# A change to a kernel

A Trainium2 kernel in raw Bass. Each change is traced through the code before it is run; then its result is given, and at the end why.

## The inputs

The reference program's inputs, by name, type and shape:

~~~text
x: float32 [16, 56, 128]
ctx_1024: float32 [16, 1500, 128]
L0_attn_Wqk_t: float32 [128, 128]
L0_attn_Wv_t: float32 [128, 128]
L0_attn_Wo_t: float32 [128, 128]
L0_attn_tau_t: float32 [16, 1, 1]
L0_attn_Wqk_c: float32 [128, 128]
L0_attn_Wv_c: float32 [128, 128]
L0_attn_Wo_c: float32 [128, 128]
L0_attn_tau_c: float32 [8, 1, 1]
L0_attn_ln1_w: float32 [128]
L0_attn_ln1_b: float32 [128]
L0_attn_ln2_w: float32 [128]
L0_attn_ln2_b: float32 [128]
L0_attn_gamma1: float32 [128]
L0_attn_gamma2: float32 [128]
L0_xattn_wq: float32 [128, 128]
L0_xattn_bq: float32 [128]
L0_xattn_wk: float32 [128, 128]
L0_xattn_bk: float32 [128]
L0_xattn_wv: float32 [128, 128]
L0_xattn_bv: float32 [128]
L0_xattn_wo: float32 [128, 128]
L0_xattn_bo: float32 [128]
L0_ffn_gate_w: float32 [8, 128]
L0_ffn_wg: float32 [8, 512, 128]
L0_ffn_wu: float32 [8, 512, 128]
L0_ffn_wd: float32 [8, 128, 512]
~~~

## The kernel

This version passes the check below. Parts that the changes do not touch are left out, as marked.

~~~python
from contextlib import ExitStack
import numpy as np
import concourse.bass as bass
from concourse import mybir
F32 = mybir.dt.float32
F32R = mybir.dt.float32r
ALU = mybir.AluOpType
ACT = mybir.ActivationFunctionType
AX = mybir.AxisListType
B, N, D, S = 16, 56, 128, 1500
H, DH = 16, 8
CH, CD = 8, 16
E, I = 8, 512
EPS = 1e-5
PAIRS = B // 2
PITCH = 64
HQ = H * N
HALF = HQ // 2
KT, KR = 12, S // 12
KC = 3
# ... lines 21 to 24 left out
GH = 4
GROUPS = H // GH
SHIFT_ROW = 3 * GH * DH
# ... lines 28 to 30 left out
MATS = ["Wqk_t", "Wv_t", "Wo_t", "Wqk_c", "Wv_c", "Wo_c", "wq", "wk", "wv", "wo0", "wo1", "wo2", "wo3"]
ROWS = ["gamma1", "gamma2", "bv", "bo"]
COLS = ["ln1_w", "ln1_b", "ln2_w", "ln2_b", "bq", "bk", "tau_t", "tau_c"]
class Steps:
    def __init__(self, engine, sem):
        self.engine, self.sem, self.n = engine, sem, 0
    def mark(self, instruction):
        instruction.then_inc(self.sem, 1)
        self.n += 1
    def wait(self):
        self.engine.wait_ge(self.sem, self.n)
    def again(self, engine):
        self.engine = engine
        return self
def shape_constants():
    row = np.arange(128)
    ident = np.eye(128)
    head = (row[:, None] // DH == np.arange(H)[None, :]) * 1.0
# ... lines 49 to 51 left out
    before = np.broadcast_to((np.arange(E)[None, :] < np.arange(E)[:, None]) * 1.0, (128, E, E)).reshape(128, -1)
# ... lines 53 to 60 left out
def build(nc, x_in, ctx_in, mats_in, rows_in, cols_in, gate_in, consts_in, const_at, wgu_in, wd_in, out):
    ctx = ExitStack()
    with ctx:
        def sb(name, shape, dt=F32):
            return ctx.enter_context(nc.sbuf_tensor(name, shape, dt))
        def sem(name):
            return ctx.enter_context(nc.semaphore(name))
        PS = ctx.enter_context(nc.psum_tensor("PS", [128, 8, 512], F32))
        X = sb("X", [128, PAIRS, D])
# ... lines 70 to 72 left out
        gate = sb("gate", [128, E])
        consts = sb("consts", [128, consts_in.shape[1]])
        MAT = {n: mats[:, k, :] for k, n in enumerate(MATS)}
        ROW = {n: rows[:, k, :] for k, n in enumerate(ROWS)}
        COL = {n: cols[:, k:k + 1] for k, n in enumerate(COLS)}
        C = {n: consts[:, a:a + w] for n, (a, w) in const_at.items()}
        stats = sb("stats", [128, PAIRS, 6])
# ... lines 80 to 85 stand in the diff
        x_loaded = sem("x_loaded")
        consts_loaded = sem("consts_loaded")
        weights_loaded = sem("weights_loaded")
        dve_steps = sem("dve_steps")
        moments_ready = sem("moments_ready")
# ... lines 91 to 96 stand in the diff
                                               ALU.subtract, ALU.mult)
# ... lines 98 to 121 stand in the diff
                body(2 * i + 1, 1, i)
                body(2 * i + 2, 0, i + 1)
            for n in range(count - 3, count):
                body(n, n % 2, n // 2)
        def exists(n, count):
            return not isinstance(n, int) or n < count
        def later(n, first):
            return not isinstance(n, int) or n >= first
# ... lines 130 to 138 left out
        k_ready = sem("k_ready")
# ... lines 140 to 144 left out
        STACK_DMAS = 3 * GROUPS
        pv_done = sem("pv_done")
        cleared = sem("cleared")
        MISC = PS[:, 7, :]
        SPARE = PS[:, 6, :]
# ... lines 150 to 152 left out
        def project_keys(pe, b, j, u, c, bank=MISC):
            if c == 0:
                pe.wait_ge(ctx_loaded[j], 16 * (u + 1))
            nc.tensor.matmul(bank[:, 0:KW], MAT["wk"], ctxT[:, j, KW * c:KW * c + KW], start=True, stop=True
                             ).then_inc(k_projected, 1)
        def project_values(pe, b, j, u, c, bank=MISC):
            if c == 0:
                pe.wait_ge(ctx_loaded[j], 16 * (u + 1))
            for t in range(4):
                k0 = KR * (4 * c + t)
# ... lines 163 to 173 stand in the diff
            act.wait_ge(k_projected, KC * b + c + 1)
            k = slice(KW * c, KW * c + KW)
            if c == 0 and later(b, 2):
                act.wait_ge(stack_loaded[j], 16 * STACK_DMAS * u)
                act.wait_ge(max_scored, QT7 * KC * (b - 1))
            nc.scalar.activation(k_hi[:, j, k], bank[:, 0:KW], ACT.Identity, bias=COL["bk"]).then_inc(k_hi_ready, 1)
            nc.scalar.activation(k_full[:, k], bank[:, 0:KW], ACT.Identity, bias=COL["bk"]).then_inc(k_ready, 1)
        def split_keys(pool, b, j, u):
            if later(b, 2):
                pool.wait_ge(stack_loaded[j], 16 * STACK_DMAS * u)
            for c in range(KC):
                pool.wait_ge(k_ready, KC * b + c + 1)
                k = slice(KW * c, KW * c + KW)
                nc.gpsimd.tensor_tensor(k_lo[:, j, k], k_full[:, k], k_hi[:, j, k].bitcast(F32), ALU.subtract
                                        ).then_inc(k_lo_ready, 1)
        def read_values(dve, b, j, c, bank=MISC):
            dve.wait_ge(v_projected, KC * b + c + 1)
            if c == 0 and later(b, 2):
                dve.wait_ge(pv_done, KT * (b - 1))
            nc.vector.tensor_tensor(
# ... lines 194 to 196 left out
                .broadcast_to([KR, 4, H // 2, 2 * DH]), ALU.add).then_inc(v_ready, 1)
# ... lines 198 to 202 left out
        with s1:
# ... lines 204 to 276 left out
            with nc.Block() as block:
# ... lines 278 to 288 left out
                def _(pool):
# ... lines 290 to 297 left out
                    def blocks(p, j):
                        if later(p, 2):
                            pool.wait_ge(logits_done, p - 1)
                        if later(p, 2):
                            for e in range(2):
                                nc.gpsimd.tensor_tensor(by_head(q_block[:, j, e, :]), batch_block(scaled, p, e),
                                                        QUARTER_MASK, ALU.mult)
                        for e in range(2):
                            last = nc.gpsimd.tensor_tensor(by_head(q_square[:, j, e, :]), batch_block(squared, p, e),
                                                           QUARTER_MASK, ALU.mult)
                        last.then_inc(blocks_pool, 1)
# ... lines 309 to 325 left out
                    nc.gpsimd.memset(gram_left[PITCH // 2:PITCH, :, :], 0.0).then_inc(left_filled, 1)
# ... lines 327 to 331 left out
                def _(act):
                    act.wait_ge(eps_added, 1)
                    nc.scalar.activation(gsum[:, 0:1], minus_half[:, 0:1], ACT.Exp)
                    act.wait_ge(consts_loaded, 48)
                    for c in range(2):
                        act.wait_ge(y_turned, c + 1)
                        nc.scalar.activation(T[:, c * 512:(c + 1) * 512], PS[:, c, :], ACT.Identity,
                                             bias=COL["ln1_b"], scale=COL["ln1_w"]).then_inc(y_copied, 1)
                    for c in range(2):
                        act.wait_ge(qk_projected, c + 1)
                        nc.scalar.copy(qkT[:, c * 512:(c + 1) * 512], PS[:, 6 + c, :]).then_inc(qk_read, 1)
# ... lines 343 to 353 left out
                    for k in range(4):
                        last = nc.scalar.activation(wo_quarter[:, k, :], wo_scaled[:, 0, :], ACT.Copy,
                                                    scale=C["quarter"][:, k:k + 1])
# ... lines 357 to 378 left out
                    for c in range(2):
                        act.wait_ge(y_turned, c + 3)
                        once = PS[:, c, :].rearrange("p (b n) -> p b n", n=PITCH).unsqueeze(2)
                        nc.scalar.activation(T2[:, 8 * c:8 * c + 8, :, :], once.broadcast_to([128, B // 2, 2, PITCH]),
                                             ACT.Identity, bias=COL["ln2_b"], scale=COL["ln2_w"]).then_inc(y_copied, 1)
# ... lines 384 to 395 left out
                    for c in range(2):
                        act.wait_ge(vc_projected, c + 1)
                        nc.scalar.copy(qkT[:, c * 512:(c + 1) * 512], PS[:, 6 + c, :]).then_inc(vc_ready, 1)
                    for c in range(2):
                        act.wait_ge(gram_shift, c + 1)
                        part = attn[:, 8 * c:8 * c + 8, :]
                        nc.scalar.activation(part, part, ACT.Exp, scale=-1.0).then_inc(gram_exp, 1)
# ... lines 403 to 408 left out
                def _(dve):
# ... lines 410 to 412 left out
                    take_moments(step, X)
                    dve.wait_ge(rstd_ready, 1)
                    normed(Y, X, rstd, y_ready)
# ... lines 416 to 421 stand in the diff
                                            ).then_inc(coef_ready, 1)
                    dve.wait_ge(coef_ready, 1)
                    def scale_tokens(c):
                        part = slice(c * 512, (c + 1) * 512)
                        dve.wait_ge(qk_read, c + 1)
                        nc.vector.scalar_tensor_tensor(squared[:, part], qkT[:, part], coef[:, 1:2], qkT[:, part],
# ... lines 428 to 431 left out
                    def blocks(p, j):
                        for e in range(2):
                            last = nc.vector.tensor_tensor(by_head(q_block[:, j, e, :]), batch_block(scaled, p, e),
                                                           QUARTER_MASK, ALU.mult)
                        last.then_inc(blocks_dve, 1)
# ... lines 437 to 450 left out
                    def normalise(p, j):
                        dve.wait_ge(exp_ready, p + 1)
                        tile = by_head(probs[:, p % PROBS, :])
                        nc.vector.tensor_reduce(out=row_sum[:, j, :], in_=tile, axis=AX.X, op=ALU.add).then_inc(sum_done, 1)
# ... lines 455 to 483 left out
                    dve.wait_ge(out1_added, PAIRS)
# ... lines 485 to 498 left out
                    for c in range(2):
                        part, least = attn[:, 8 * c:8 * c + 8, :], gmin[:, 8 * c:8 * c + 8]
# ... lines 501 to 504 left out
                        step.wait()
                        step.mark(nc.vector.tensor_reduce(out=least, in_=part, axis=AX.X, op=ALU.min))
                        step.wait()
                        nc.vector.tensor_tensor(part, part, least.unsqueeze(2).broadcast_to(half_of), ALU.subtract
                                                ).then_inc(gram_shift, 1)
                    for c in range(2):
                        part, total = attn[:, 8 * c:8 * c + 8, :], gsum[:, 8 * c:8 * c + 8]
                        dve.wait_ge(gram_exp, c + 1)
                        step.mark(nc.vector.tensor_reduce(out=total, in_=part, axis=AX.X, op=ALU.add))
                        step.wait()
                        step.mark(nc.vector.reciprocal(total, total))
                        step.wait()
# ... lines 517 to 529 left out
                def _(pe):
                    def turn_tokens(number):
                        for c in range(2):
                            pe.wait_ge(y_ready, 2 * number + c + 1)
                            for p in range(4):
                                last = nc.tensor.transpose(PS[:, c, 128 * p:128 * p + 128], Y[:, 4 * c + p, :], C["ident"])
# ... lines 536 to 617 left out
                        turn_probs(p, 1)
                        if p >= 1:
                            project_heads(p - 1)
# ... lines 621 to 627 stand in the diff
                        twice = T2[:, b, :, :].rearrange("p a n -> p (a n)")
                        mm = nc.tensor.matmul(PS[:, 2 + b // 4, 128 * (b % 4):128 * (b % 4) + 128], twice, MAT["Wqk_c"],
                                              start=True, stop=True)
                        if b % 4 == 3:
                            mm.then_inc(qkc_projected, 1)
                    pe.wait_ge(k_ready, KC)
# ... lines 634 to 686 left out
        with s2:
# ... lines 688 to 707 left out
            def bank_turns():
                bank_of, uses = {}, 0
                for t in range(KT):
                    first, second, third = max_chunks(t)
# ... lines 712 to 719 left out
                return bank_of
            BANK_OF = bank_turns()
# ... lines 722 to 728 stand in the diff
            Y2 = q_all[:, :].rearrange("p (a d) -> p a d", a=PAIRS)
            q_hi = sb2("q_hi", [128, B * PITCH], F32R)
            k_stack = sb2("k_stack", [SHIFT_ROW + 1, 2, GROUPS, S], F32R)
            q_block_hi = sb2("q_block_hi", [128, 2, HQ], F32R)
            q_copies = sb2("q_copies", [SHIFT_ROW, GROUPS, B, N], F32R)
            q_stack = sb2("q_stack", [128, 2, HQ], F32R)
            chunk_max = sb2("chunk_max", [128, QT7, KC])
            P = sb2("P", [KR, RING, HQ])
            ones_row = P[:, :, :].rearrange("p a n -> p (a n)")[0:1, 0:S]
            neg_rows = sb2("neg_rows", [HALF_ROWS, 2, 2, 128], F32R)
# ... lines 739 to 751 stand in the diff
            rows_ready = sem("rows_ready")
            shift_loaded = [sem("shift_loaded_0"), sem("shift_loaded_1")]
            max_taken = sem("max_taken")
# ... lines 755 to 758 left out
            den_done = sem("den_done")
            den_inverted = sem("den_inverted")
# ... lines 761 to 766 stand in the diff
            with nc.Block() as block:
                @block.sync
                def _(sp):
                    def load_stack(b, j):
                        if isinstance(b, int) and b < 2:
                            sp.wait_ge(k_lo_ready, KC * (b + 1))
                        else:
                            sp.wait_ge(s_done, KT * (b - 1))
                        for q, part in enumerate((k_hi, k_lo, k_hi)):
# ... lines 776 to 804 stand in the diff
                            load_shift(b + 1, 1 - j, 0)
                        if exists(b + 3, B):
                            sp.wait_ge(v_projected, KC * (b + 2))
                            load_ctx(sp, b + 3, 1 - j)
                        if exists(b + 1, B):
                            load_shift(b + 1, 1 - j, 1)
                    pipelined(sp, period, B)
                    for e in range(2):
                        load_gate_up(sp, e, e)
# ... lines 814 to 822 stand in the diff
                                                q.broadcast_to([128, H, N]),
                                                C["head"].unsqueeze(2).broadcast_to([128, H, N]), ALU.mult
                                                ).then_inc(q_blocks, 1)
                    def stack_queries(b, j):
                        lay = [SHIFT_ROW, GROUPS, GH, N]
                        own = C["quarter"][0:SHIFT_ROW, :].unsqueeze(1).unsqueeze(3).broadcast_to(lay)
                        nc.gpsimd.tensor_tensor(
# ... lines 830 to 840 stand in the diff
                                pool.wait_ge(s_done, KT * b)
                            stack_queries(b + 1, 1 - j)
                        if exists(b + 2, B):
# ... lines 844 to 857 stand in the diff
                        act.wait_ge(max_turned, 2 * b + a + 1)
                        r = slice(0, HALF_TILES[a].stop - HALF_TILES[a].start)
                        nc.scalar.mul(neg_rows[r, j, a, :], turn_bank(b, a)[r, 0:128], -1.0).then_inc(rows_ready, 1)
                    def exps(b, t):
                        act.wait_ge(s_done, KT * b + t + 1)
                        if later(b, 1) or t >= RING:
                            act.wait_ge(pv_done, KT * b + t - RING + 1)
                        nc.scalar.activation(P[:, t % RING, :].rearrange("p (a n) -> p a n", a=2),
                                             PS[0:KR, 2 * (t % 2):2 * (t % 2) + 2, 0:HALF], ACT.Exp).then_inc(p_ready, 1)
                    def copy_sums(b):
                        act.wait_ge(pv_done, KT * (b + 1))
                        act.wait_ge(o_scaled, b + 1)
                        nc.scalar.copy(heads_sum[:, :], OSUM).then_inc(o_copied, 1)
                    for a in range(2):
                        negate_rows(0, 0, 0, a)
                    def period(b, j, u):
                        for t in range(KT):
# ... lines 875 to 880 left out
                            if t == SUMS_SLOT and later(b, 1):
                                copy_sums(b - 1)
                    pipelined(act, period, B)
                    copy_sums(B - 1)
# ... lines 885 to 904 stand in the diff
                                                in_=PS[:, max_bank(b, n), 0:KW], axis=AX.X, op=ALU.max
                                                ).then_inc(max_taken, 1)
                    def join_max(b, a):
                        tiles = HALF_TILES[a]
                        dve.wait_ge(max_taken, QT7 * KC * b + tiles.stop * KC)
                        if later(b, 1):
                            dve.wait_ge(max_turned, 2 * b)
                        nc.vector.tensor_reduce(out=max_turn[:, a, 0:tiles.stop - tiles.start], in_=chunk_max[:, tiles, :],
                                                axis=AX.X, op=ALU.max).then_inc(max_ready, 1)
# ... lines 914 to 923 left out
                    def scale_heads(b):
                        dve.wait_ge(den_inverted, 2 * b + 2)
                        nc.vector.tensor_tensor(heads_out2[:, :], heads_out2[:, :], heads_sum[:, :], ALU.mult
                                                ).then_inc(o_scaled, 1)
                    def residual(b, j, u):
                        dve.wait_ge(out_done, b + 1)
                        r = slice(PITCH * j, PITCH * j + N)
                        nc.vector.tensor_tensor(X[r, bass.ds(u, 1), :], X[r, bass.ds(u, 1), :],
                                                OUT2[r, :].unsqueeze(1), ALU.add).then_inc(x2_ready, 1)
                    take_chunks(0, 0, range(QT7 * KC))
                    take_chunks(1, 1, range(AHEAD))
                    def period(b, j, u):
                        for t in range(KT):
                            first, second, third = max_chunks(t)
# ... lines 938 to 956 left out
                    scale_heads(B - 1)
                    residual(B - 1, 1, PAIRS - 1)
# ... lines 959 to 974 stand in the diff
                            pe.wait_ge(*last_use[index])
# ... lines 976 to 990 stand in the diff
                    def turn_max(b, a):
                        pe.wait_ge(max_ready, 2 * b + a + 1)
                        if later(b, 1):
                            take_bank(BANK_OF["turn", a], (rows_ready, 2 * b + a + 1))
                        elif a == 1:
                            pe.wait_ge(rows_ready, 1)
                        nc.tensor.transpose(turn_bank(b, a)[:, 0:128], max_turn[:, a, :], C["ident"]).then_inc(max_turned, 1)
                    def scores(b, j, u, t):
                        if t == 0:
                            pe.wait_ge(stack_loaded[j], 16 * STACK_DMAS * (u + 1))
# ... lines 1001 to 1004 left out
                        if t == KT - 1 and exists(b + 2, B):
                            pe.wait_ge(k_lo_ready, KC * (b + 3))
# ... lines 1007 to 1013 left out
                    def weigh(b, j, t):
                        pe.wait_ge(p_ready, KT * b + t + 1)
                        if t == 0:
                            if later(b, 1):
                                pe.wait_ge(den_inverted, 2 * b)
                            pe.wait_ge(v_ready, KC * (b + 1))
# ... lines 1020 to 1031 left out
                    def project_out(b, j):
                        pe.wait_ge(o_scaled, b + 2)
                        take_bank(BANK_OF["out", 0], (x2_ready, b + 1))
                        for n in range(4):
                            last = nc.tensor.matmul(OUT2[PITCH * j:PITCH * j + N, :], heads_out2[:, N * n:N * n + N],
                                                    MAT[f"wo{n}"], start=(n == 0), stop=(n == 3))
# ... lines 1038 to 1043 stand in the diff
                    for index in TURNING_BANKS:
                        last_use[index] = (max_taken, QT7 * KC)
# ... lines 1046 to 1052 stand in the diff
                                last_use[BANK_OF["max", n]] = (max_taken, QT7 * KC * (b + 1) + n + 1)
                        for t in range(KT):
                            first, second, third = max_chunks(t)
# ... lines 1056 to 1096 left out
        with s3:
            UNITS = 2 * IT
            Y3 = sb3("Y3", [128, PAIRS, D])
# ... lines 1100 to 1115 left out
            y3_ready = sem("y3_ready")
# ... lines 1117 to 1150 left out
            with nc.Block() as block:
                @block.sync
                def _(sp):
                    sp.wait_ge(y3_ready, 2)
                    for b, n, tile, row, size in moves:
                        r0 = PITCH * (b % 2) + n
                        sp.dma_start(X3[row:row + size, tile, :], X[r0:r0 + size, b // 2, :]).then_inc(moved, 16)
                    def period(e, j, u):
                        if not isinstance(e, int) or e + 1 < E:
                            if later(e, 1):
                                sp.wait_ge(y3_ready, 2)
                                sp.wait_ge(w_split, e)
                                load_gate_up(sp, e + 1, 1 - j)
                                sp.wait_ge(y3_ready, 2)
# ... lines 1165 to 1170 left out
                @block.gpsimd
                def _(pool):
                    def split(e, j):
# ... lines 1174 to 1180 stand in the diff
                            split(e + 1, 1 - j)
                    experts(pool, period)
                @block.scalar
                def _(act):
                    def round_weights(e, j, u):
                        if later(e, 2):
                            act.wait_ge(up_done, UNITS * (e - 1))
                        act.wait_ge(gate_up_loaded[j], 16 * (u + 1))
                        nc.scalar.copy(w_hi[:, j, :], w_gate_up[:, j, :]).then_inc(w_rounded, 1)
                    act.wait_ge(x2_ready, B)
                    round_weights(0, 0, 0)
                    for c in range(2):
                        act.wait_ge(y3_turned, c + 1)
                        rows_, part = slice(c * HALF, (c + 1) * HALF), PS[:, c, :].rearrange("p (b n) -> p b n", n=PITCH)
# ... lines 1195 to 1197 left out
                    def period(e, j, u):
                        for k in range(UNITS):
# ... lines 1200 to 1207 left out
                            if k == 1 and (not isinstance(e, int) or e + 1 < E):
                                round_weights(e + 1, 1 - j, u if j == 0 else u + 1)
                    experts(act, period)
                @block.vector
# ... lines 1212 to 1218 stand in the diff
                        nc.vector.tensor_tensor(T_lo[:, part], T3[:, part], T_hi[:, part].bitcast(F32), ALU.subtract
                                                ).then_inc(*((summed, FREE_BANKS) if c == 0 else (t_split, 1)))
                    def route(k):
                        all_pairs = [128, TT, E, E]
                        if k == 0:
# ... lines 1224 to 1226 left out
                            step.wait()
# ... lines 1228 to 1232 left out
                        if k == 1:
                            step.wait()
# ... lines 1235 to 1239 left out
                        if k == 2:
                            step.wait()
                            step.mark(nc.vector.tensor_tensor(beats[:, :, :, :], beats[:, :, :, :], ties[:, :, :, :], ALU.add))
                        if k == 3:
                            step.wait()
                            step.mark(nc.vector.tensor_reduce(out=rank[:, :, :], in_=beats[:, :, :, :], axis=AX.X, op=ALU.add))
                        if k == 5:
                            step.wait()
# ... lines 1248 to 1250 left out
                            step.wait()
                            step.mark(nc.vector.tensor_reduce(out=weight_sum[:, :], in_=weight[:, :, :], axis=AX.X, op=ALU.add))
                        if k == 6:
                            step.wait()
                            step.mark(nc.vector.reciprocal(weight_sum[:, :], weight_sum[:, :]))
                        if k == 7:
                            step.wait()
                            step.mark(nc.vector.tensor_tensor(weight[:, :, :], weight[:, :, :],
                                                              weight_sum[:, :].unsqueeze(2).broadcast_to([128, TT, E]), ALU.mult))
                            step.wait()
# ... lines 1261 to 1274 left out
                    def period(e, j, u):
                        for k in range(UNITS):
# ... lines 1277 to 1279 left out
                            nc.vector.tensor_tensor(
                                hidden[:, j, t, c * HALF:(c + 1) * HALF], gated[:, k % 2, :], PS[:, 2 + k % 2, 0:HALF],
                                ALU.mult).then_inc(hidden_ready, 1)
# ... lines 1283 to 1290 left out
                def _(pe):
                    for c in range(2):
                        pe.wait_ge(y3_ready, c + 1)
                        for p in range(4):
                            last = nc.tensor.transpose(PS[:, c, 128 * p:128 * p + 128], Y3[:, 4 * c + p, :], C["ident"])
# ... lines 1296 to 1373 left out
~~~

## The check

Each version is built for the chip and then run in the instruction-level simulator with its race detector on. The run must end, and the outputs must be finite and agree with the reference within bounds. A version can fail by a data race, a semaphore race, a deadlock, NaN or inf, wrong values, a read of memory that it has not written, or a refusal by the build. The simulator fills memory that was never written with NaN and refuses most reads of bytes that still belong to an earlier tile.

## Change 1, to the kernel above

~~~diff
--- before.py
+++ after.py
@@ -80,6 +80,8 @@
         moments = sb("moments", [128, PAIRS, 2])
         rstd = sb("rstd", [128, PAIRS])
         rstd_once = sb("rstd_once", [128, PAIRS])
+        mean_shift = sb("mean_shift", [128, PAIRS])
+        bq_scaled = sb("bq_scaled", [128, 1])
         minus_half = sb("minus_half", [128, PAIRS])
         T = sb("T", [128, PAIRS * 128])
         Tb = T[:, :].rearrange("p (b n) -> p b n", n=PITCH)
@@ -91,6 +93,14 @@
         eps_added = sem("eps_added")
         rstd_ready = sem("rstd_ready")
         steps_of = {}
+        def take_stats(src, pairs):
+            for p in pairs:
+                last = nc.vector.bn_stats(out=stats[:, p, :], in_=src[:, p, :])
+            return last
+        def join_stats(pairs):
+            for p in pairs:
+                last = nc.vector.bn_aggr(out=moments[:, p, :], in_=stats[:, p, :])
+            last.then_inc(moments_ready, 1)
         def normed(dst, src, scale, ready):
             for p in range(PAIRS):
                 last = nc.vector.tensor_scalar(dst[:, p, :], src[:, p, :], moments[:, p, 0:1], scale[:, p:p + 1],
@@ -98,24 +108,21 @@
                 if p % (PAIRS // 2) == PAIRS // 2 - 1:
                     last.then_inc(ready, 1)
         def take_moments(step, src):
-            for p in range(PAIRS):
-                last = nc.vector.bn_stats(out=stats[:, p, :], in_=src[:, p, :])
-            step.mark(last)
+            step.mark(take_stats(src, range(PAIRS)))
             step.wait()
-            for p in range(PAIRS):
-                last = nc.vector.bn_aggr(out=moments[:, p, :], in_=stats[:, p, :])
-            last.then_inc(moments_ready, 1)
+            join_stats(range(PAIRS))
         def layernorm(dve, step, number, src, dst, ready):
             take_moments(step, src)
             dve.wait_ge(rstd_ready, number + 1)
             normed(dst, src, rstd, ready)
-        def power(pool, number, dst, factor, added):
-            nc.gpsimd.tensor_scalar(dst[:, :], moments[:, :, 1], factor, added, ALU.mult, ALU.add).then_inc(eps_added, 1)
+        def power(pool, number, dst, factor, added, pairs=slice(0, PAIRS)):
+            nc.gpsimd.tensor_scalar(dst[:, pairs], moments[:, pairs, 1], factor, added, ALU.mult, ALU.add
+                                    ).then_inc(eps_added, 1)
             pool.wait_ge(eps_added, number + 2)
-            nc.gpsimd.tensor_tensor(dst[:, :], dst[:, :], minus_half[:, :], ALU.pow).then_inc(rstd_ready, 1)
-        def layernorm_power(pool, number):
+            nc.gpsimd.tensor_tensor(dst[:, pairs], dst[:, pairs], minus_half[:, pairs], ALU.pow).then_inc(rstd_ready, 1)
+        def layernorm_power(pool, number, pairs=slice(0, PAIRS)):
             pool.wait_ge(moments_ready, number)
-            power(pool, number, rstd, 1.0, EPS)
+            power(pool, number, rstd, 1.0, EPS, pairs)
         def pipelined(engine, body, count):
             body(0, 0, 0)
             with engine.Fori(0, (count - 4) // 2) as i:
@@ -163,11 +170,11 @@
                 last = nc.tensor.matmul(bank[0:KR, 128 * t:128 * t + 128], ctxT[:, j, k0:k0 + KR], MAT["wv"],
                                         start=True, stop=True)
             last.then_inc(v_projected, 1)
-        def first_keys(pe, b):
+        def first_keys(pe):
             for c in range(KC):
                 if c > 0:
-                    pe.wait_ge(k_ready, KC * b + c)
-                project_keys(pe, b, b, 0, c)
+                    pe.wait_ge(k_ready, c)
+                project_keys(pe, 0, 0, 0, c)
         def read_keys(act, b, j, u, c, bank=MISC):
             if later(b, 1):
                 act.wait_ge(k_lo_ready, KC * (b - 1) + c + 1)
@@ -416,6 +423,7 @@
                     dve.wait_ge(rstd_ready, 2)
                     normed(Z, X, rstd_once, z_ready)
                     dve.wait_ge(consts_loaded, 48)
+                    nc.vector.tensor_scalar(bq_scaled[:, :], COL["bq"], DH ** -0.5, None, ALU.mult)
                     nc.vector.tensor_scalar(coef[:, 0:1], COL["tau_t"], 2.0 / DH ** 0.5, None, ALU.mult)
                     nc.vector.tensor_scalar(coef[:, 1:2], COL["tau_t"], -1.0 / DH ** 0.5, None, ALU.mult)
                     nc.vector.tensor_scalar(coef[:, 2:3], COL["tau_c"], -2.0 / N ** 0.5, None, ALU.mult
@@ -621,7 +629,7 @@
                     attend(PAIRS - 1)
                     project_heads(PAIRS - 1)
                     pe.wait_ge(out1_added, PAIRS)
-                    first_keys(pe, 0)
+                    first_keys(pe)
                     turn_tokens(1)
                     pe.wait_ge(y_copied, 4)
                     for b in range(B):
@@ -722,7 +730,7 @@
             def bank(name, n):
                 return PS[:, BANK_OF[name, n], :]
             def max_bank(b, n):
-                return BANK_OF["max", n] if later(b, 1) else (n + 4) % 6
+                return BANK_OF["max", n] if later(b, 1) else 2 + n % 4
             def turn_bank(b, a):
                 return bank("turn", a) if later(b, 1) else MISC
             q_all = sb2("q_all", [128, B * PITCH])
@@ -739,13 +747,20 @@
             heads_sum = sb2("heads_sum", [128, 4 * N])
             heads_out2 = sb2("heads_out2", [128, 4 * N])
             y2_ready = sem("y2_ready")
+            shift_negated = sem("shift_negated")
+            y2_rest = sem("y2_rest")
             y2_turned = sem("y2_turned")
             y2_copied = sem("y2_copied")
             q_projected = sem("q_projected")
-            q_split = sem("q_split")
+            q_scaled = sem("q_scaled")
+            q_rounded = sem("q_rounded")
+            q_first = sem("q_first")
+            q_rest = sem("q_rest")
+            first_blocks = sem("first_blocks")
             ones_ready = sem("ones_ready")
             ones_loaded = sem("ones_loaded")
             q_blocks = sem("q_blocks")
+            first_copies_loaded = sem("first_copies_loaded")
             copies_loaded = sem("copies_loaded")
             q_stacked = sem("q_stacked")
             max_turned = sem("max_turned")
@@ -761,6 +776,9 @@
             o_scaled = sem("o_scaled")
             out_done = sem("out_done")
             x2_ready = sem("x2_ready")
+            TURN_REST, PROJECT_REST = 8, 12
+            FIRST_KEY_BANKS = [MISC, SPARE, MISC]
+            REST = [slice(2 * PITCH, 8 * PITCH), slice(8 * PITCH, B * PITCH)]
             OSUM = PS[:, 6, 0:4 * N]
             DEN = PS[:, 6, 4 * N:8 * N]
             OUT2 = bank("out", 0)[:, 0:D]
@@ -776,29 +794,29 @@
                             for g in range(GROUPS):
                                 sp.dma_start(k_stack[32 * q:32 * q + 32, j, g, :].bitcast(F32),
                                              part[32 * g:32 * g + 32, j, :].bitcast(F32)).then_inc(stack_loaded[j], 16)
-                    def load_copies():
-                        sp.wait_ge(q_split, 2)
+                    def load_copies(batches, loaded):
                         for q, part in enumerate((q_hi[:, :].bitcast(F32), q_hi[:, :].bitcast(F32), q_all[:, :])):
                             for g in range(GROUPS):
-                                sp.dma_start(q_copies[32 * q:32 * q + 32, g, :, :].bitcast(F32),
+                                sp.dma_start(q_copies[32 * q:32 * q + 32, g, batches, :].bitcast(F32),
                                              part[32 * g:32 * g + 32].rearrange("p (b n) -> p b n", n=PITCH)
-                                             [:, :, 0:N]).then_inc(copies_loaded, 16)
+                                             [:, batches, 0:N]).then_inc(loaded, 16)
                     def load_shift(b, j, a):
                         sp.wait_ge(rows_ready, 2 * b + a + 1)
                         for r, t in enumerate(range(HALF_TILES[a].start, HALF_TILES[a].stop)):
                             sp.dma_start(q_stack[SHIFT_ROW:SHIFT_ROW + 1, j, 128 * t:128 * t + 128].bitcast(F32),
                                          neg_rows[r:r + 1, j, a, :].bitcast(F32)).then_inc(shift_loaded[j], 16)
                     load_stack(0, 0)
+                    sp.wait_ge(q_first, 1)
+                    load_copies(slice(0, 2), first_copies_loaded)
                     sp.wait_ge(ones_ready, 1)
-                    for j in range(2):
-                        for g in range(GROUPS):
-                            sp.dma_start(k_stack[SHIFT_ROW:SHIFT_ROW + 1, j, g, :].bitcast(F32), ones_row
-                                         ).then_inc(ones_loaded, 16)
-                    load_copies()
+                    sp.dma_start(k_stack[SHIFT_ROW:SHIFT_ROW + 1, :, :, :].rearrange("p j g k -> p (j g) k").bitcast(F32),
+                                 ones_row.unsqueeze(1).broadcast_to([1, 2 * GROUPS, S])).then_inc(ones_loaded, 16)
+                    for a in range(2):
+                        load_shift(0, 0, a)
                     sp.wait_ge(v_projected, KC)
                     load_ctx(sp, 2, 0)
-                    for a in range(2):
-                        load_shift(0, 0, a)
+                    sp.wait_ge(q_rest, 1)
+                    load_copies(slice(2, B), copies_loaded)
                     def period(b, j, u):
                         if exists(b + 1, B):
                             load_stack(b + 1, 1 - j)
@@ -814,9 +832,17 @@
                         load_down(sp, e, e)
                 @block.gpsimd
                 def _(pool):
+                    layernorm_power(pool, 3, slice(0, 1))
+                    pool.wait_ge(rstd_ready, 4)
                     nc.gpsimd.memset(ones_row, 1.0).then_inc(ones_ready, 1)
-                    layernorm_power(pool, 3)
-                    split_keys(pool, 1, 1, 0)
+                    pool.wait_ge(ones_ready, 1)
+                    layernorm_power(pool, 4, slice(1, PAIRS))
+                    pool.wait_ge(rstd_ready, 5)
+                    nc.gpsimd.tensor_tensor(mean_shift[:, 1:PAIRS], moments[:, 1:PAIRS, 0], rstd[:, 1:PAIRS], ALU.mult
+                                            ).then_inc(shift_negated, 1)
+                    pool.wait_ge(shift_negated, 1)
+                    nc.gpsimd.tensor_scalar(mean_shift[:, 1:PAIRS], mean_shift[:, 1:PAIRS], -1.0, None, ALU.mult
+                                            ).then_inc(shift_negated, 1)
                     def blocks(b, j):
                         q = q_hi[:, :].bitcast(F32).rearrange("p (b n) -> p b n", n=PITCH)[:, bass.ds(b, 1), 0:N]
                         nc.gpsimd.tensor_tensor(q_block_hi[:, j, :].rearrange("p (h n) -> p h n", h=H),
@@ -830,11 +856,17 @@
                             q_stack[0:SHIFT_ROW, j, :].rearrange("p (g h n) -> p g h n", g=GROUPS, h=GH),
                             q_copies[:, :, bass.ds(b, 1), :].bitcast(F32).broadcast_to(lay), own, ALU.mult
                             ).then_inc(q_stacked, 1)
-                    pool.wait_ge(q_split, 1)
-                    blocks(0, 0)
+                    pool.wait_ge(q_first, 1)
                     blocks(1, 1)
-                    pool.wait_ge(copies_loaded, 16 * STACK_DMAS)
+                    split_keys(pool, 1, 1, 0)
+                    pool.wait_ge(q_rounded, 2)
+                    rest = slice(2 * PITCH, B * PITCH)
+                    nc.gpsimd.tensor_tensor(q_all[:, rest], q_all[:, rest], q_hi[:, rest].bitcast(F32), ALU.subtract
+                                            ).then_inc(q_rest, 1)
+                    pool.wait_ge(first_copies_loaded, 16 * STACK_DMAS)
                     stack_queries(0, 0)
+                    nc.gpsimd.tensor_tensor(X[:, :, :], X[:, :, :], ROW["bo"].unsqueeze(1).broadcast_to([128, PAIRS, D]),
+                                            ALU.add).then_inc(o_scaled, 1)
                     def period(b, j, u):
                         if exists(b + 1, B):
                             if later(b, 1):
@@ -844,14 +876,32 @@
                             pool.wait_ge(max_scored, QT7 * KC * (b + 1))
                             blocks(b + 2, j)
                             split_keys(pool, b + 2, j, u + 1)
+                        if isinstance(b, int) and b == 0:
+                            pool.wait_ge(copies_loaded, 16 * STACK_DMAS)
                     pipelined(pool, period, B)
                 @block.scalar
                 def _(act):
-                    for c in range(KC):
-                        read_keys(act, 1, 1, 0, c)
-                    for c in range(2):
+                    def copy_y2(c, dst, src):
                         act.wait_ge(y2_turned, c + 1)
-                        nc.scalar.copy(T[:, c * 512:(c + 1) * 512], PS[:, c, :]).then_inc(y2_copied, 1)
+                        nc.scalar.copy(dst, src).then_inc(y2_copied, 1)
+                    read_keys(act, 1, 1, 0, 0, FIRST_KEY_BANKS[0])
+                    copy_y2(0, T[:, 0:2 * PITCH], PS[:, 1, 0:2 * PITCH])
+                    for c in range(1, KC):
+                        read_keys(act, 1, 1, 0, c, FIRST_KEY_BANKS[c])
+                    act.wait_ge(shift_negated, 2)
+                    for p in range(1, PAIRS):
+                        last = nc.scalar.activation(Y2[:, p, :], X[:, p, :], ACT.Identity, bias=mean_shift[:, p:p + 1],
+                                                    scale=rstd[:, p:p + 1])
+                        if p in (3, PAIRS - 1):
+                            last.then_inc(y2_rest, 1)
+                    for c, part in enumerate(REST):
+                        copy_y2(c + 1, T[:, part], PS[:, 6:8, :].rearrange("p a n -> p (a n)")[:, part])
+                    for c, part in enumerate(REST):
+                        act.wait_ge(q_projected, c + 2)
+                        nc.scalar.activation(q_all[:, part], PS[:, 0:2, :].rearrange("p a n -> p (a n)")[:, part],
+                                             ACT.Identity, bias=bq_scaled[:, :], scale=DH ** -0.5).then_inc(q_scaled, 1)
+                        act.wait_ge(q_scaled, c + 1)
+                        nc.scalar.copy(q_hi[:, part], q_all[:, part]).then_inc(q_rounded, 1)
                     def negate_rows(b, j, u, a):
                         if a == 0 and later(b, 2):
                             act.wait_ge(shift_loaded[j], 16 * QT7 * u)
@@ -885,20 +935,32 @@
                 @block.vector
                 def _(dve):
                     step = steps_of["dve"].again(dve)
-                    layernorm(dve, step, 3, X, Y2, y2_ready)
-                    dve.wait_ge(y2_ready, 2)
-                    nc.vector.tensor_tensor(X[:, :, :], X[:, :, :], ROW["bo"].unsqueeze(1).broadcast_to([128, PAIRS, D]),
-                                            ALU.add).then_inc(o_scaled, 1)
-                    projected = PS[:, 2:4, :].rearrange("p a n -> p (a n)")
-                    for c, part in enumerate((slice(0, 2 * PITCH), slice(2 * PITCH, B * PITCH))):
-                        dve.wait_ge(q_projected, c + 1)
-                        step.mark(nc.vector.tensor_scalar(q_all[:, part], projected[:, part], COL["bq"], DH ** -0.5,
-                                                          ALU.add, ALU.mult))
-                        step.wait()
-                        step.mark(nc.vector.tensor_copy(q_hi[:, part], q_all[:, part]))
-                        step.wait()
-                        nc.vector.tensor_tensor(q_all[:, part], q_all[:, part], q_hi[:, part].bitcast(F32), ALU.subtract
-                                                ).then_inc(q_split, 1)
+                    step.mark(take_stats(X, range(1)))
+                    step.wait()
+                    join_stats(range(1))
+                    take_stats(X, range(1, 4))
+                    dve.wait_ge(rstd_ready, 4)
+                    nc.vector.tensor_scalar(Y2[:, 0, :], X[:, 0, :], moments[:, 0, 0:1], rstd[:, 0:1], ALU.subtract, ALU.mult
+                                            ).then_inc(y2_ready, 1)
+                    step.mark(take_stats(X, range(4, PAIRS)))
+                    step.wait()
+                    join_stats(range(1, PAIRS))
+                    first = slice(0, 2 * PITCH)
+                    dve.wait_ge(q_projected, 1)
+                    step.mark(nc.vector.tensor_scalar(q_all[:, first], PS[:, 0, first], COL["bq"], DH ** -0.5,
+                                                      ALU.add, ALU.mult))
+                    step.wait()
+                    step.mark(nc.vector.tensor_copy(q_hi[:, first], q_all[:, first]))
+                    step.wait()
+                    for a in range(2):
+                        heads = slice(H // 2 * a, H // 2 * a + H // 2)
+                        lay = [128, H // 2, N]
+                        nc.vector.tensor_tensor(q_block_hi[:, 0, HALF * a:HALF * a + HALF].rearrange("p (h n) -> p h n", n=N),
+                                                q_hi[:, 0:N].bitcast(F32).unsqueeze(1).broadcast_to(lay),
+                                                C["head"][:, heads].unsqueeze(2).broadcast_to(lay), ALU.mult
+                                                ).then_inc(first_blocks, 1)
+                    nc.vector.tensor_tensor(q_all[:, first], q_all[:, first], q_hi[:, first].bitcast(F32), ALU.subtract
+                                            ).then_inc(q_first, 1)
                     def take_max(b, j, n):
                         dve.wait_ge(max_scored, QT7 * KC * b + n + 1)
                         nc.vector.tensor_reduce(out=chunk_max[:, n // KC, n % KC:n % KC + 1],
@@ -959,16 +1021,30 @@
                 @block.tensor
                 def _(pe):
                     pe.wait_ge(v_ready, KC)
-                    first_keys(pe, 1)
-                    for c in range(2):
-                        pe.wait_ge(y2_ready, c + 1)
-                        for p in range(4):
-                            last = nc.tensor.transpose(PS[:, c, 128 * p:128 * p + 128], Y2[:, 4 * c + p, :], C["ident"])
-                        last.then_inc(y2_turned, 1)
-                    for c in range(2):
-                        pe.wait_ge(y2_copied, c + 1)
-                        nc.tensor.matmul(PS[:, 2 + c, :], MAT["wq"], T[:, c * 512:(c + 1) * 512], start=True, stop=True
-                                         ).then_inc(q_projected, 1)
+                    def first_key(c):
+                        project_keys(pe, 1, 1, 0, c, FIRST_KEY_BANKS[c])
+                    first_key(0)
+                    first_key(1)
+                    pe.wait_ge(y2_ready, 1)
+                    nc.tensor.transpose(PS[:, 1, 0:2 * PITCH], Y2[:, 0, :], C["ident"]).then_inc(y2_turned, 1)
+                    pe.wait_ge(y2_copied, 1)
+                    nc.tensor.matmul(PS[:, 0, 0:2 * PITCH], MAT["wq"], T[:, 0:2 * PITCH], start=True, stop=True
+                                     ).then_inc(q_projected, 1)
+                    pe.wait_ge(k_ready, KC + 1)
+                    first_key(2)
+                    def turn_rest():
+                        pe.wait_ge(k_ready, 2 * KC)
+                        for c, pairs in enumerate((range(1, 4), range(4, PAIRS))):
+                            pe.wait_ge(y2_rest, c + 1)
+                            for p in pairs:
+                                last = nc.tensor.transpose(PS[:, 6 + c, 128 * (p % 4):128 * (p % 4) + 128], Y2[:, p, :],
+                                                           C["ident"])
+                            last.then_inc(y2_turned, 1)
+                    def project_rest():
+                        for c, part in enumerate(REST):
+                            pe.wait_ge(y2_copied, c + 2)
+                            nc.tensor.matmul(PS[:, 0:2, :].rearrange("p a n -> p (a n)")[:, part], MAT["wq"], T[:, part],
+                                             start=True, stop=True).then_inc(q_projected, 1)
                     last_use = {}
                     def take_bank(index, released):
                         if index in last_use:
@@ -976,15 +1052,19 @@
                         last_use[index] = released
                     def max_scores(b, j, n):
                         if n == 0:
-                            pe.wait_ge(q_blocks, b + 1)
+                            if later(b, 1):
+                                pe.wait_ge(q_blocks, b)
+                            else:
+                                pe.wait_ge(first_blocks, 1)
                         if n < KC:
                             pe.wait_ge(k_hi_ready, KC * b + n + 1)
                         if later(b, 1):
                             take_bank(max_bank(b, n), (max_taken, QT7 * KC * b + n + 1))
-                        elif n == 4:
-                            pe.wait_ge(q_split, 2)
-                        elif n >= 6:
-                            pe.wait_ge(max_taken, n - 5)
+                        else:
+                            if n == 3 * KC:
+                                pe.wait_ge(first_blocks, 2)
+                            if n >= 4:
+                                pe.wait_ge(max_taken, n - 3)
                         t, c = n // KC, n % KC
                         nc.tensor.matmul(PS[:, max_bank(b, n), 0:KW], q_block_hi[:, j, 128 * t:128 * t + 128],
                                          k_hi[:, j, KW * c:KW * c + KW], start=True, stop=True).then_inc(max_scored, 1)
@@ -1038,6 +1118,10 @@
                         last.then_inc(out_done, 1)
                     for n in range(QT7 * KC):
                         max_scores(0, 0, n)
+                        if n == TURN_REST:
+                            turn_rest()
+                        if n == PROJECT_REST:
+                            project_rest()
                         if n == HALF_TILES[0].stop * KC + 5:
                             turn_max(0, 0)
                     turn_max(0, 1)
@@ -1046,7 +1130,7 @@
                     pe.wait_ge(rows_ready, 2)
                     for n in range(AHEAD):
                         max_scores(1, 1, n)
-                    pe.wait_ge(ones_loaded, 16 * 2 * GROUPS)
+                    pe.wait_ge(ones_loaded, 16)
                     def period(b, j, u):
                         if not isinstance(b, int) or b < B - 2:
                             for n in range(AHEAD - len(TURNING_BANKS), AHEAD):
@@ -1174,7 +1258,7 @@
                         pool.wait_ge(w_rounded, e + 1)
                         nc.gpsimd.tensor_tensor(w_lo[:, j, :], w_gate_up[:, j, :], w_hi[:, j, :].bitcast(F32), ALU.subtract
                                                 ).then_inc(w_split, 1)
-                    layernorm_power(pool, 4)
+                    layernorm_power(pool, 5)
                     split(0, 0)
                     def period(e, j, u):
                         if not isinstance(e, int) or e + 1 < E:
@@ -1212,7 +1296,7 @@
                 def _(dve):
                     step = steps_of["dve"].again(dve)
                     dve.wait_ge(x2_ready, B)
-                    layernorm(dve, step, 4, X, Y3, y3_ready)
+                    layernorm(dve, step, 5, X, Y3, y3_ready)
                     dve.wait_ge(y3_copied, 2)
                     for c in range(2):
                         part = slice(c * HALF, (c + 1) * HALF)
~~~

### Trace

1. Inventory, in diff order.
- New `mean_shift` and `bq_scaled`. Helpers `take_stats` and `join_stats` split `take_moments`; `power` gains `pairs`.
- `first_keys` handles only batch 0. `bq_scaled` is written by the vector queue in stage 1.
- `max_bank(0,n)` becomes `2 + n % 4`. New semaphores, `REST`, `FIRST_KEY_BANKS`.
- Sync: copies split as `0:2` and `2:B`, one ones DMA, shifts moved earlier.
- Pool: two powers, mean_shift, q subtraction, X plus bo. Scalar: Y2 pairs 1..7, T copies, q scaling and rounding.
- Vector: pair 0, first q, q_block_hi slot 0.
- Tensor: banks 0, 1, 6, 7 reused; new waits. Stage 3 number is 5.

2. Do the norm counters agree? `layernorm_power(pool, 3)` waits `moments_ready` 3, eps 5, and then gives `rstd_ready` 4. `join_stats(range(1))` adds moment 3, `join_stats(range(1, PAIRS))` adds 4. Number 4 waits eps 6 and gives rstd 5. Stage 3 number 5 waits moments 5, eps 7, and layernorm waits rstd 6. The numbers meet exactly.

3. Are the partial statistics ordered? Pair 0 is marked and awaited before `bn_aggr`. Pairs 1..3 are unmarked, but pairs 4..7 follow on the same strict FIFO queue and the last is marked and awaited. Pool reads moments column 0 while vector later writes columns 1..7: disjoint. The Y2 read of `moments[:, 0, 0:1]` follows `rstd_ready` 4, hence moment 3.

4. mean_shift: the product follows `pool.wait_ge(rstd_ready, 5)`, the negation follows `shift_negated` 1, and scalar waits for 2. Result X*rstd - mean*rstd is the same norm. Column 0 is never read. `bq_scaled` is written after `consts_loaded` 48 and before the `coef_ready` increment; (q+b)s equals qs + bs. Both are [128,1] operands when ACTIVATE takes them, which is legal.

5. Y2 aliases `q_all`. Can a q write destroy Y2 unread? Vector writes `q_all[:, 0:128]` after `q_projected` 1, which follows PE's transpose of Y2 pair 0. Scalar writes 128..511 after `q_projected` 2 and 512..1023 after 3; PE issues both after both `turn_rest` transposes, and its matmuls complete in order. The alias is covered.

6. Startup PE banks.
- Key 0 goes to bank 7, key 1 to bank 6, pair 0 transpose to bank 1, q projection to bank 0. Key 2 reuses 7 after `k_ready` KC+1, the read of key 0.
- `turn_rest` waits `k_ready` 6, so banks 6 and 7 are drained; pairs 1..3 fill 6 at columns 128..511, pairs 4..7 fill 7.
- Scalar's flat slices 128:512 and 512:1024 match those positions.
- `project_rest` rewrites bank 0: vector's read finished before `first_blocks` through `step.wait()`. It rewrites bank 1, whose scalar read ended at `y2_copied` 1. Outputs are 384 and 512 columns, each inside one bank.

7. Max chunks of batch 0 use banks 2,3,4,5. n=4 reuses 2 and waits `max_taken` 1; n=12 reuses 2 and waits 9 (chunk 8); n=20 reuses 2 and waits 17 (chunk 16). Tiles 0..2 end at column 384, inside HALF=448; n=9 begins columns 384:512 and waits `first_blocks` 2. Before batch 1, `rows_ready` 2 implies both joins and thus `max_taken` 21, and scalar queue order implies that q was read out of banks 0 and 1. So no old bank is still being read.

8. `turn_max(0,0)` writes bank 7. It comes at `HALF_TILES[0].stop * KC + 5`; the value is in left-out lines, but for stop 3 or 4 this is 14 or 17, after n=12. `project_rest` at 12 waited `y2_copied` 3, the read of bank 7.

9. Is there a cycle at start? Scalar reads key 0, then needs `y2_turned` 1. PE issues keys 0 and 1 without waiting, then needs `y2_ready` 1 from vector, which needs pool's first power only. Vector then joins pairs 1..7 before waiting `q_projected` 1. Pool finishes mean_shift before waiting `q_first`. PE at n=8 needs `y2_rest` from scalar, already fed. At n=12 it needs `y2_copied` 3, fed by `turn_rest`; its `max_taken` 9 comes from vector, which has passed `q_first`. Scalar reaches `negate_rows` after `q_projected` 3, and PE later issues the transpose it waits on. Every wait points backwards.

10. Sync queue: `q_first`, `ones_ready`, then rows 1 and 2, then ctx 2, then `q_rest`. Rows need neither ctx 2 nor the remaining copies. `q_rest` comes from pool after `q_rounded` 2 and does not need sync. Pool's `stack_queries(0,0)` needs the first 12 DMAs, 192, already issued. `stack_queries(1,1)` reads batch 1, inside `0:2`; the end of period 0 waits `copies_loaded` 192 before batch 2. Keys of batch 2 depend on ctx 2, issued before period 0. No loop closes.

11. Do the first-copy DMAs overlap writers? They read q columns 0:128; scalar and pool write from 128. Pool's subtraction follows `q_rounded` 2. Pool `blocks(1,1)` uses slot 1 and raises `q_blocks` to 1, which matches wait b for b=1; `blocks(2,0)` raises 2 after `max_scored` 21, ordering vector's slot 0 write through PE.

12. Ones DMA: target [1,8,1500], source repeated to the same shape; the Trainium skill's DMA page permits a source to repeat, and the destination names each element once. Partition comes from dim 0. The single DMA gives 16, matching `ones_loaded` 16. P is overwritten only by exps after PE waited for that DMA.

13. X plus bo on pool: could it race with readers? Scalar reads X for pairs 1..7 before its `q_rounded` 2; vector's pair 0 read reaches it through `y2_ready`, PE, scalar; the stats reads precede moment 4. The residual write needs `out_done`, hence `o_scaled` 2.

14. Two engines now increment `o_scaled`. Can vector's first increment satisfy `copy_sums(0)`, which waits 1? `scale_heads(0)` waits `den_inverted` 2 and reads `heads_sum`, which `copy_sums(0)` writes. The wait on `o_copied` and inversion lines are left out; any valid production of `heads_sum` goes through `copy_sums(0)`, which waits pool's increment. The printed part does not show an escape, though this stays the least visible link.

15. Stale or missing names: removed `q_split` waits are all replaced, and `ones_loaded` is adjusted. T's first 128 columns are read by PE before and are not rewritten. Added SBUF is 36 bytes of data per partition; the total cannot be formed.

16. Weighing: no printed fault. The riskiest access is pool's in-place X add with its shared `o_scaled`, closed by `pool.wait_ge(q_rounded, 2)` for readers and by `act.wait_ge(o_scaled, b + 1)` for the later increment. Next is bank 0 reuse, closed by `first_blocks`. The forecast is a pass, with residual doubt in the left-out denominator lines.

Verdict before the run: it passes the check (chance of passing: 82 in 100).

### Result

The version passed the check. It also gave the right result on a Trainium2 chip.

## Why change 1 passed

A near version failed with a data race:

~~~text
RaceCondition: Single-core race (core 0)
READ(q_copies) without proper synchronization with prior op WRITE(q_copies) that updates copies_loaded to 16, but this READ only waited on copies_loaded >= 0. The prior op is SDMA packets on HWDGE queue of SP (qSPDynamicHW) engines 0,1,2,3,4,5,6,7,8,9,10,11,12,13,14,15 (#41 on engine 0).
Prior Instruction I-1281 :  SP DMACopy wait:S[q_rest]>=1 out=[dt.float32@q_copies_set+112:[[3584, 32], [56, 14], [1, 56]]] in=[dt.float32@q_hi_set+128:[[1024, 32], [64, 14], [1, 56]]] queue=qSPDynamicHW mode=Copy oob_is_err=True cce_op=AluOpType.bypass single_packet=False ant_dge_precooked=False  update:S[copies_loaded]+=16
[cut]
~~~

From that version to this one:

~~~diff
--- before.py
+++ after.py
@@ -872,6 +872,4 @@
                             if later(b, 1):
                                 pool.wait_ge(s_done, KT * b)
-                            if isinstance(b, int) and b == 1:
-                                pool.wait_ge(copies_loaded, 16 * STACK_DMAS)
                             stack_queries(b + 1, 1 - j)
                         if exists(b + 2, B):
@@ -879,4 +877,6 @@
                             blocks(b + 2, j)
                             split_keys(pool, b + 2, j, u + 1)
+                        if isinstance(b, int) and b == 0:
+                            pool.wait_ge(copies_loaded, 16 * STACK_DMAS)
                     pipelined(pool, period, B)
                 @block.scalar
~~~

The place that could most easily have broken is Pool's first read of `q_copies` for batch 2. Those bytes come from `load_copies(slice(2, B), copies_loaded)`, issued only after `sp.wait_ge(q_rest, 1)`. The code rule decides: `pipelined` calls `body(0, 0, 0)` with an integer, then builds batches 1 to 12 inside `engine.Fori`, where `b` is not an integer, and 13 to 15 as integers again. The near version guarded its wait with `isinstance(b, int) and b == 1`, which is never true, so no wait was emitted and `stack_queries(b + 1, 1 - j)` read batch 2 unguarded.

The message agrees: the writing DMA starts at `q_copies_set+112`, which is 2 × 56, covers 14 batches and waited for `q_rest`; the read had waited only for `copies_loaded >= 0`. It does not print the reader, which is likely Pool's `stack_queries` for batch 2.

This version tests `b == 0`, which does occur, at the end of the period. Pool waits for 16 × 12 = 192 before entering the loop. That is all 12 DMAs, and the DMA skill page says that only the full increment means that the data has landed. Batch 1 is covered by `first_copies_loaded`. The version passed in the simulator and, separately, was right on the chip; the near version on a chip: not run.

The trace in hindsight. The forecast was right. Step 10 decided it: it places the 192 wait at the end of period 0, ahead of batch 2, and puts batch 1 inside `0:2`. It does not record that a test for batch 1 could never fire inside `Fori`, and step 16 ranks the X add and bank 0 above this access. No step's conclusion proves false here, but step 9 says too much where it has PE issue keys 0 and 1 "without waiting": `pe.wait_ge(v_ready, KC)` stands before them, and `project_keys` waits for `ctx_loaded` at chunk 0. Steps 8 and 14 rested partly on left-out lines: the value of `HALF_TILES` and the chain from `den_inverted` to `heads_sum`. The pass settles that no fault showed there in the checked run; it does not show the missing lines.

To carry over. When a wait is placed under a Python test of the loop index, list which indices the loop builder passes as integers: a test that requires an integer, such as `isinstance(b, int) and b == 1`, emits nothing for an index that is not an integer inside `Fori`, so there a wait kept under such a test must stand in an unrolled trip before the first read.
